# A change to a kernel

A Trainium2 kernel in raw Bass. Each change is traced through the code before it is run; then its result is given, and at the end why.

## The inputs

From the reference program:

~~~python
kernel_name = 'mk_vit_tower_d2_tok_img768_r4_b35e6d'
~~~

The reference program's inputs, by name, type and shape:

~~~text
x: float32 [16, 96, 96, 3]
L0_tok_W_proj: float32 [768, 192]
L0_tok_b_proj: float32 [192]
L0_tok_cls_token: float32 [1, 1, 192]
L0_tok_pos_embedding: float32 [37, 192]
L0_attn_ln1_g: float32 [192]
L0_attn_ln1_b: float32 [192]
L0_attn_Wq: float32 [192, 192]
L0_attn_bq: float32 [192]
L0_attn_Wk: float32 [192, 16]
L0_attn_bk: float32 [16]
L0_attn_Wv: float32 [192, 16]
L0_attn_bv: float32 [16]
L0_attn_ln2_g: float32 [192]
L0_attn_ln2_b: float32 [192]
L0_attn_Wg: float32 [192, 8]
L0_attn_bg: float32 [8]
L0_attn_W1: float32 [8, 192, 768]
L0_attn_b1: float32 [8, 768]
L0_attn_W2: float32 [8, 768, 192]
L0_attn_b2: float32 [8, 192]
L0_ffn_w1: float32 [192, 96]
L0_ffn_b1: float32 [96]
L0_ffn_w2: float32 [96, 8]
L0_ffn_b2: float32 [8]
L0_ffn_down_w: float32 [8, 192, 256]
L0_ffn_down_b: float32 [8, 256]
L0_ffn_up_w: float32 [8, 256, 192]
L0_ffn_gamma: float32 [192]
L0_ffn_beta: float32 [192]
L1_attn_w_qkv: float32 [192, 576]
L1_attn_w_proj: float32 [192, 192]
L1_attn_b_proj: float32 [192]
L1_attn_temperature: float32 [12, 1, 1]
L1_ffn_slots: float32 [64, 192]
L1_ffn_scale: float32 [64]
L1_ffn_fc1_weight: float32 [64, 192, 768]
L1_ffn_fc1_bias: float32 [64, 768]
L1_ffn_fc2_weight: float32 [64, 768, 192]
L1_ffn_fc2_bias: float32 [64, 192]
L1_ffn_norm_weight: float32 [192]
~~~

## The kernel

This version passes the check below. Parts that the changes do not touch are left out, as marked.

~~~python
from contextlib import ExitStack
import numpy as np
import concourse.bass as bass
from concourse import mybir
F32 = mybir.dt.float32
I32 = mybir.dt.int32
ALU = mybir.AluOpType
ACT = mybir.ActivationFunctionType
X = mybir.AxisListType.X
B, IMG, PATCH, CH = 16, 96, 16, 3
D = 192
KH = D // 2
KQ = D // 3
S = (IMG // PATCH) ** 2 + 1
NTOK = B * S
IPT = 3
TR = IPT * S
TT = -(-B // IPT)
NPAD = TR * TT
LAST = NTOK - (TT - 1) * TR
NH = NTOK // 2
HEADS, HD = 12, 16
HH = HEADS // 2
HW = HH * S
NE = 8
FF = 768
FT = FF // 128
DZ = 256
ZT = DZ // 128
SLOTS = 64
GS = 8
NG = SLOTS // GS
QP = GS // 2
# ... lines 34 to 39 left out
RT = 64
UNITS = (NTOK - 1) // RT
UR = 2 * RT
HOME = UNITS * RT
EARLY = 2
KA, KB = 128, D - 128
LEVELS = -(-(NTOK - RT) // RT)
# ... lines 47 to 59 left out
        lo, hi = CONSTS[name]
# ... lines 61 to 91 left out
def bcast(ap, axis, n):
    ap = ap.unsqueeze(axis)
    shape = list(ap.shape)
    shape[axis] = n
    return ap.broadcast_to(shape)
def vit_tower(nc, w, consts, out):
    with ExitStack() as ctx:
# ... lines 99 to 101 left out
        def sem(name):
            if name not in sems:
                sems[name] = ctx.enter_context(nc.semaphore(name))
            return sems[name]
        ps = ctx.enter_context(nc.psum_tensor("ps", [128, 8, 512], F32))
        fc1 = sb("fc1", [128, 2, QP * 3 * FF])
        fc2 = sb("fc2", [128, 2, GS * FT * D])
        fc1v = fc1[:, :, :].rearrange("p u (q c f) -> p u q c f", q=QP, c=3)
        fc2v = fc2[:, :, :].rearrange("p u (s m d) -> p u s m d", s=GS, m=FT)
        wa, wb = fc1[:, 1, :], fc2[:, 1, :]
        at = [0, 0]
        def carve(which, parts, n):
            lo = at[which]
            at[which] = lo + n
            assert at[which] <= QP * 3 * FF
            return (wa, wb)[which][0:parts, lo:lo + n]
        w1_cols = fc1[:, :, :].rearrange("p u n -> p (u n)")[:, 0:NE * 2 * FF]
        w1r = w1_cols.rearrange("p (e k f) -> p e k f", e=NE, k=2)
        w2_cols = fc2[:, 0, :]
        w2r = w2_cols.rearrange("p (e m d) -> p e m d", e=NE, m=FT)
        at[0] = NE * 2 * FF - QP * 3 * FF
        wproj = carve(0, 128, KT * D).rearrange("p (k d) -> p k d", k=KT)
        downr = carve(0, 128, 2 * 3 * DZ).rearrange("p (u c f) -> p u c f", u=2, c=3)
        upr = carve(0, 128, 2 * ZT * D).rearrange("p (u j d) -> p u j d", u=2, j=ZT)
        xin = carve(1, B * WP, PATCH * IMG * CH).rearrange("p (r v c) -> p r v c", r=PATCH, v=WP)
        patT = carve(1, 128, KT * B * 36).rearrange("p (k n) -> p k n", k=KT)
        at[1] = 0
        rep = carve(1, TR, IPT * TR).rearrange("p (r n) -> p r n", r=IPT)
        kblk = carve(1, KH, 2 * 2 * 2 * HW).rearrange("p (u c i n) -> p u c i n", u=2, c=2, i=2)
        vblk = carve(1, TR, 2 * 2 * 4 * 51).rearrange("p (u n c) -> p u n c", u=2, c=51)
        qT = carve(1, KH, 2 * NPAD).rearrange("p (c n) -> p c n", c=2)
        kT = carve(1, KH, 2 * NPAD).rearrange("p (c n) -> p c n", c=2)
        ob = carve(1, 128, 2 * D).rearrange("p (u d) -> p u d", u=2)
        at[1] = 0
        hT = carve(1, 128, (ZT + 1) * NPAD).rearrange("p (m n) -> p m n", m=ZT + 1)
        ohT = carve(1, 128, NPAD)
        xs = carve(1, UR, UNITS * D).rearrange("p (u d) -> p u d", u=UNITS)
        xk = carve(1, 128, 2 * 2 * UR).rearrange("p (v k n) -> p v k n", v=2, k=2)
        hs = carve(1, UR, FF)
        hk = carve(1, 128, FT * UR).rearrange("p (m n) -> p m n", m=FT)
        ys = carve(1, UR, UNITS * D).rearrange("p (u d) -> p u d", u=UNITS)
        zeros = carve(1, UR, D)
        krot, ktmp, kq = (carve(0, TR, TT * HD).rearrange("p (t d) -> p t d", t=TT) for _ in range(3))
        order = carve(1, TR, NCONST - NKEEP)
        before, ones = order[:, 0:TR], order[:, TR:2 * TR]
        level, tile_number = order[:, 2 * TR:2 * TR + LEVELS], order[0:1, 2 * TR + LEVELS:2 * TR + LEVELS + UNITS]
# ... lines 148 to 154 stand in the diff
        prow = carve(0, TR, TT * NE).rearrange("p (t e) -> p t e", t=TT)
        row_sum = carve(0, TR, TT)
        row_home = carve(0, TR, TT)
        row_place = carve(0, TR, TT)
        hot = carve(0, TR, EARLY * TT * UR).rearrange("p (v t n) -> p v t n", v=EARLY, t=TT)
        places = order[:, 2 * TR + LEVELS + UNITS:2 * TR + LEVELS + UNITS + EARLY * UR].rearrange("p (v n) -> p v n", v=EARLY)
        zT = (hT[:, 0:ZT, :], xs.rearrange("p u d -> p (u d)")[:, 0:ZT * NPAD].rearrange("p (m n) -> p m n", m=ZT))
        rT = hT[0:KH, ZT, :]
        cst = sb("cst", [128, NKEEP])
        def const(name, parts=128):
            lo, hi = CONSTS[name]
            return cst[0:parts, lo:hi]
        ident = const("ident")
# ... lines 168 to 187 left out
        m6 = sb("m6", [TR, 4, TT])
        sst = sb("sst", [SLOTS, 12])
        place = sb("place", [TR, TT], I32)
        tile_expert = sb("tile_expert", [1, UNITS], I32)
        xsorted = nc.dram_tensor("xsorted", (UNITS * UR, D), F32).ap()
        ysorted = nc.dram_tensor("ysorted", (HOME + NE * RT, D), F32).ap()
# ... lines 194 to 234 left out
        oh = share(TR, TT, NE)
# ... lines 236 to 241 left out
        comb = share(TR, TT, SLOTS)
        yg = share(128, 2, 3, QP, 32)
        hid = share(128, FF)
        hidT = share(128, FT, 2, 128)
        yslot = share(128, D)
        xe = share(TR, TT, GS, B)
        cmT = share(128, NPAD)
        mxd = share(SLOTS, 2, B)
        mxc = share(TR, 2, TT)
        disp = cmT[0:SLOTS, :]
        def load(eng, dst, src, name):
            eng.dma_start(dst, src).then_inc(sem(name), 16)
        def rowb(v, n):
            return v.unsqueeze(0).broadcast_to([n, v.shape[0]])
        w2d = w["L0_attn_W2"].rearrange("e (p m) d -> p e m d", m=FT)
        downd = w["L0_ffn_down_w"].rearrange("e (c p) f -> e p c f", c=3)
        upd = w["L0_ffn_up_w"].rearrange("e (p j) d -> e p j d", j=ZT)
        downbd = w["L0_ffn_down_b"].rearrange("e (p j) -> e p j", j=ZT)
        fc1d = w["L1_ffn_fc1_weight"].rearrange("(g q two) (p c) f -> g q (two p) (c f)", q=QP, two=2, c=3)
        fc1t = w["L1_ffn_fc1_weight"].rearrange("(g q two) (p c) f -> g c (two p) q f", q=QP, two=2, c=3)
        fc2d = w["L1_ffn_fc2_weight"].rearrange("(g s) (p m) d -> g s p (m d)", s=GS, m=FT)
# ... lines 263 to 265 left out
        def expert_loads(sp, lo, hi):
            wide = w["L0_attn_W1"][lo:hi].rearrange("e k f -> k e f")
            load(sp, w1r[:, lo:hi, 0], wide[0:KA], "ld_moe")
            load(sp, w1r[0:KB, lo:hi, 1], wide[KA:D], "ld_moe")
        def down_load(sp, u, e):
            for n in range(2):
                load(sp, downr[KQ * n:KQ * n + KQ, u], downd[e], f"ld_down_{u}")
            load(sp, downb[:, u], downbd[e], f"ld_down_{u}")
        def up_load(sp, u, e):
            load(sp, upr[:, u], upd[e], f"ld_up_{u}")
        def fc1_load(sp, u, q, g):
            load(sp, fc1[:, u, q * 3 * FF:(q + 1) * 3 * FF], fc1d[g, q], f"ld_fc1_{u}")
        def fc1_third(sp, u, c, g, q0=0, q1=QP):
            load(sp, fc1v[:, u, q0:q1, c, :], fc1t[g, c][:, q0:q1, :], f"ld_fc1_{u}")
        def fc2_load(sp, u, g, lo=0, hi=GS):
            for i in range(lo, hi):
                par, slot = i // QP, i % QP * 2 + i // QP
                load(sp, fc2[:, u, slot * FT * D:(slot + 1) * FT * D], fc2d[g, slot], f"ld_fc2_{u}_{par}")
# ... lines 284 to 289 stand in the diff
            load(sp, fb1[0:GS, u], fb1d[g], f"ld_fb1_{u}")
        def bias2_load(sp, u, g):
            load(sp, fb2[0:GS, u], fb2d[g], f"ld_fb2_{u}")
        patches = fc1[0:B * WP, 0, 0:WP * PDIM].rearrange("p (v f) -> p v f", v=WP)
# ... lines 294 to 302 left out
        def emb_in(m, n):
            return ps[0:KH, 4 + 2 * m + n, 0:288].rearrange("p (x b y) -> p b y x", x=3, b=B)
        def hid_out(k, par):
            return hidT[:, 3 * k:3 * k + 3, par, :].rearrange("p m (q two b) -> p m q two b", q=QP, two=2)[:, :, :, par, :]
        def hid_in(k, par):
            return ps[:, 3 + k, 0:384].rearrange("p (m q two b) -> p m q two b", m=3, q=QP, two=2)[:, :, :, par, :]
        NORM = {n: i for i, n in enumerate(("ln1", "ln2", "ffn", "ln3", "tok"))}
        ROOT = {n: i for i, n in enumerate(("ln1", "in0", "ln2", "slots", "ffn", "u", "ln3", "tok0", "tok"))}
        VARIANCE = {n: i for i, n in enumerate(("in0", "ln2", "slots", "ffn", "u", "ln3", "tok0"))}
        VARIANCE["ln1"] = VARIANCE["in0"]
        TURN = {n: i for i, n in enumerate(("ln1", "ln2", "ffn", "ln3", "tok"))}
        PAIRS = B // 2
# ... lines 315 to 319 left out
        def _(sp):
            load(sp, cst[:, :], consts[:, 0:NKEEP], "ld_cst")
            xd = w["x"].rearrange("b (v r) x c -> (b v) r (x c)", v=WP)
            for k in range(4):
                load(sp, xin[:, 4 * k:4 * k + 4].rearrange("p r v c -> p r (v c)"), xd[:, 4 * k:4 * k + 4], f"ld_x{k}")
                if k == 0:
                    load(sp, wproj[:], w["L0_tok_W_proj"].rearrange("(k p) d -> p k d", p=128), "ld_wproj")
            for i, n in enumerate(("ln1_g", "ln1_b", "ln2_g", "ln2_b")):
                for k in range(2):
                    load(sp, lnv[:, i, k:k + 1], w[f"L0_attn_{n}"][KH * k:KH * k + KH].unsqueeze(1), "ld_ln")
# ... lines 330 to 368 left out
            load(sp, w1r[KB:KB + 1, :, 1], w["L0_attn_b1"].unsqueeze(0), "ld_moe")
            sp.wait_ge(sem("scattered"), 16 * TT)
            for lo, hi, name in ((EARLY, EARLY + 1, "ld_xs_first"), (EARLY + 1, UNITS, "ld_xs_rest")):
                for u in range(2):
                    load(sp, xs[RT * u:RT * u + RT, lo:hi],
                         xsorted[HOME * u:HOME * u + HOME].rearrange("(k p) d -> p k d", p=RT)[:, lo:hi], name)
# ... lines 375 to 380 left out
            for p in range(UNITS):
                sp.wait_ge(sem("y_out"), p + 1)
                for u in range(2 if p < NE else 1):
                    load(sp, ysorted[HOME * u + RT * p:HOME * u + RT * p + RT], ys[RT * u:RT * u + RT, p], "st_sorted")
# ... lines 385 to 389 left out
            for q in range(QP):
# ... lines 391 to 393 left out
            for q in range(QP):
# ... lines 395 to 397 left out
            sp.wait_ge(sem("tp"), 3 * TURN["tok"] + 3)
            load(sp, ht_rows[:, :], fc1d[NG - 1, QP - 1], "ld_extra")
# ... lines 400 to 404 left out
            def refill(u, g, last=False):
                sp.wait_ge(sem("fc1_used"), g * 3 + 6)
                bias1_load(sp, u, g + 2)
                for q in range(QP - (last and u == 1)):
                    fc1_load(sp, u, q, g + 2)
# ... lines 410 to 415 stand in the diff
            sp.wait_ge(sem("fc1_used"), 4)
            bias1_load(sp, 0, 2)
            fc1_third(sp, 0, 0, 2)
# ... lines 419 to 421 left out
            for q0 in (0, QP // 2):
                fc1_third(sp, 0, 2, 2, q0, q0 + QP // 2)
# ... lines 424 to 426 left out
            refill(1, 1)
            with sp.Fori(1, NG // 2 - 2) as g2:
                for u in range(2):
# ... lines 430 to 435 stand in the diff
            for j in range(TT // 2):
                sp.wait_ge(sem("out_ready"), j + 1)
                n = 2 if j < TT // 2 - 1 else 1
                to = rows[2 * j * TR:(2 * j + n) * TR].rearrange("(t p) d -> p t d", p=TR)
                load(sp, to[0:even], h[0:even, 2 * j:2 * j + n, :], "stored")
                load(sp, to[even:TR], h[even:TR, 2 * j:2 * j + n, :], "stored")
            load(sp, rows[full:NTOK], h[0:LAST, TT - 1, :], "stored")
            sp.wait_ge(sem("stored"), 16 * (2 * (TT // 2) + 1))
        def embed(pe, mm, k):
            for v in range(2):
                pe.wait_ge(sem(f"patches_copied{v}"), k + 1)
            for m in range(2):
                for n in range(2):
                    ins = mm(ps[0:KH, 4 + 2 * m + n, 0:288], wproj[:, k, KH * m:KH * m + KH],
# ... lines 450 to 453 left out
        def _(pe):
            idn = ident
            def mm(o, l, r, start=True, stop=True, **k):
                return pe.matmul(o, l, r, start=start, stop=stop, **k)
            def keep_clock(bank, n):
                for _ in range(n):
                    mm(ps[:, bank, 0:384], ident, cst[:, 0:384])
            def to_features(name, src):
                for j in range(TT // 2):
                    for i in range(2):
                        tt = 2 * j + i
                        pe.wait_ge(sem("rows"), TT * NORM[name] + tt + 1)
# ... lines 466 to 469 left out
            def projection(j):
                pe.wait_ge(sem("o_cols"), PROJ_PAIRS[j])
                pe.wait_ge(sem("s_read"), PAIRS - 2 + j)
                for i in range(2):
                    tt = 2 * j + i
                    for k in range(2):
                        ins = mm(ps[0:TR, PROJ_BANK[j], D * i:D * i + D], xT[:, k, TR * tt:TR * tt + TR],
# ... lines 477 to 553 left out
            for k in range(KT):
# ... lines 555 to 565 left out
                if k >= 1:
                    embed(pe, mm, k - 1)
            embed(pe, mm, KT - 1)
# ... lines 569 to 575 left out
            keep_clock(7, 5)
# ... lines 577 to 579 left out
            for tt in range(TT):
                pe.wait_ge(sem("cols"), 3 * TURN["ln1"] + tt // 2 + 1)
                for k in range(2):
                    ins = mm(ps[0:TR, 3 + tt // 2, W3 * (tt % 2):W3 * (tt % 2) + W3],
# ... lines 584 to 586 left out
            keep_clock(7, 18)
            to_features("ln2", t)
            pe.wait_ge(sem("ld_small"), 16 * N_SMALL)
            for tt in range(TT):
                pe.wait_ge(sem("cols"), 3 * TURN["ln2"] + tt // 2 + 1)
                for k in range(2):
                    ins = mm(ps[0:TR, 6, NE * tt:NE * tt + NE], xT[:, k, TR * tt:TR * tt + TR], wg0[:, k, :],
                             k == 0, k == 1)
# ... lines 595 to 602 stand in the diff
            def pick(p):
                pe.wait_ge(sem("hot"), p + 1)
                if p >= 1:
                    pe.wait_ge(sem("xk"), p)
                for k in range(2):
                    n = (KA, KB)[k]
                    for tt in range(TT):
                        ins = mm(ps[0:n, 7, UR * k:UR * k + UR], t[:, tt, KA * k:KA * k + n], hot[:, p, tt, :],
                                 tt == 0, tt == TT - 1)
                ins.then_inc(sem("x_tp"), 1)
            def x_transposes(p):
                if p == EARLY:
                    pe.wait_ge(sem("ld_xs_first"), 32)
                if p == EARLY + 1:
                    pe.wait_ge(sem("ld_xs_rest"), 32)
                if p >= 1:
                    pe.wait_ge(sem("xk"), p)
                for k in range(2):
                    ins = pe.transpose(ps[0:(KA, KB)[k], 7, UR * k:UR * k + UR], xs[:, p, KA * k:KA * k + (KA, KB)[k]], idn)
                ins.then_inc(sem("x_tp"), 1)
            def up(p):
# ... lines 624 to 626 left out
                for n in range(2):
                    for k in range(2):
                        rows = (KA, KB + 1)[k]
                        ins = mm(ps[0:RT, n, 0:384], xk[0:rows, p % 2, k, 0:RT],
                                 w1_cols[0:rows, bass.ds(extra[p] * (2 * FF) + (FF * k + 384 * n), 384)], k == 0, k == 1)
                        if p < NE:
                            ins = mm(ps[RT:UR, n, 0:384], xk[0:rows, p % 2, k, RT:UR],
                                     w1r[0:rows, p, k, 384 * n:384 * n + 384], k == 0, k == 1)
                    ins.then_inc(sem("up_mm"), 1)
            def h_transposes(p):
                pe.wait_ge(sem("gelu"), 2 * p + 2)
                for n in range(2):
                    for m in range(3):
                        ins = pe.transpose(ps[:, 4 + n, 128 * m:128 * m + 128], hs[:, 3 * n + m:FF:FT], idn)
                    ins.then_inc(sem("h_tp"), 1)
            def down(p):
# ... lines 643 to 646 left out
                for m in range(FT):
                    ins = mm(ps[0:RT, 6, 0:D], hk[:, m, 0:RT],
                             w2_cols[:, bass.ds(extra[p] * (FT * D) + D * m, D)], m == 0, m == FT - 1)
                    if p < NE:
                        ins = mm(ps[RT:UR, 6, 0:D], hk[:, m, RT:UR], w2r[:, p, m, :], m == 0, m == FT - 1)
                ins.then_inc(sem("moe_y_mm"), 1)
            keep_clock(4, 5)
# ... lines 654 to 660 left out
            extra += [expert_of(5)]
            for p in range(UNITS):
                h_transposes(p)
                if p == 0:
# ... lines 665 to 675 stand in the diff
            ins.then_inc(sem("ohT_tp"), 1)
            pe.wait_ge(sem("ohT"), 2)
            pe.wait_ge(sem("ld_b2"), 16)
            for tt in range(TT):
                ins = mm(ps[0:TR, tt // 2, D * (tt % 2):D * (tt % 2) + D], ohT[:, TR * tt:TR * tt + TR], b2pad[:])
            ins.then_inc(sem("b2_mm"), 1)
            pe.wait_ge(sem("slots_rows"), 1)
            for c in range(2):
# ... lines 684 to 690 stand in the diff
                for i in range(2):
                    tt = 2 * j + i
                    pe.wait_ge(sem("rows"), TT * NORM["ffn"] + tt + 1)
                    for c in range(3):
# ... lines 695 to 697 left out
                ins.then_inc(sem("tp"), 1)
            pe.wait_ge(sem("cols"), 3 * TURN["ffn"] + 3)
            for c in range(3):
                for n in range(2):
# ... lines 702 to 712 stand in the diff
                                     x64[KQ * n:KQ * n + KQ, c, :], c == 0, c == 2)
                            if c == 2:
                                ins.then_inc(sem("ffn_z_mm"), 1)
            def expert_pair(e2, last):
                for u in range(2):
                    e = e2 * 2 + u
                    if not (last and u):
                        hidden(1 - u, e2 + u, e * 4 + 4)
                    pe.wait_ge(sem("ffn_z"), e * 4 + 4)
                    pe.wait_ge(sem(f"ld_up_{u}"), e2 * 16 + 16)
                    for tt in range(TT):
                        if tt >= 2:
                            pe.wait_ge(sem("ffn_y"), e * TT + tt)
                        else:
                            pe.wait_ge(sem("ffn_y"), e * TT + 1)
                        for j in range(ZT):
# ... lines 729 to 739 stand in the diff
            keep_clock(7, 11)
            to_features("ln3", t)
            pe.wait_ge(sem("cols"), 3 * TURN["ln3"] + 2)
            keys_queries(0, (0, 1))
            for tt in range(TT):
                pe.wait_ge(sem("cols"), 3 * TURN["ln3"] + tt // 2 + 1)
                for k in range(2):
                    ins = mm(ps[0:TR, 4 + tt // 2, D * (tt % 2):D * (tt % 2) + D], xT[:, k, TR * tt:TR * tt + TR],
# ... lines 748 to 754 left out
            for j in range(3):
                ins = mm(ps[0:TR, 5 + j, 0:2 * D], idn[0:TR, 0:TR],
                         h[:, 2 * j:2 * j + 2, :].rearrange("p a b -> p (a b)"), True, False, skip_group_check=True)
                if j < 2:
                    ins.then_inc(sem(("cm_tp", "fc1_used")[j]), (1, 3)[j])
            keep_clock(3, 5)
            to_features("tok", t)
            pe.wait_ge(sem("slT"), 1)
            for n in range(2):
                pe.wait_ge(sem("cols"), 3 * TURN["tok"] + n + 2)
                for k in range(2):
                    ins = mm(ps[SLOTS * n:SLOTS * n + SLOTS, n, 0:NH], slT[:, k, 0:SLOTS], xT[:, k, NH * n:NH * n + NH], k == 0, k == 1)
                ins.then_inc(sem("disp_mm"), 1)
            pe.wait_ge(sem("logits"), 2)
# ... lines 769 to 772 left out
            sel = const("sel")
            def hidden_bias(u, loads):
                pe.wait_ge(sem(f"ld_fb1_{u}"), loads)
                for n in range(2):
                    mm(ps[:, n, 0:384], sel, fb1[:, u, 384 * n:384 * n + 384], True, False, skip_group_check=True)
# ... lines 778 to 784 left out
            for c in range(3):
                for tt in range(TT):
                    n = IPT if tt < TT - 1 else 1
                    if c == 0:
                        pe.wait_ge(sem("dm"), tt // 2 + 1)
                    for par in range(2):
# ... lines 791 to 806 stand in the diff
                                ins = mm(ps[32 * q:32 * q + 32, n, 0:384], yg[:, u, c, q, :],
                                         weights[:, c, 384 * n:384 * n + 384], False, c == 2,
# ... lines 809 to 814 stand in the diff
                    ins.then_inc(sem("cm_tp"), 1)
                    pe.wait_ge(sem("hid"), g * 2 + 2)
                    pe.wait_ge(sem("cmT"), g * 2 + 2)
                    for m in range(FT):
                        ins = pe.transpose(ps[:, 3 + m // 3, 128 * (m % 3):128 * (m % 3) + 128], hid[:, m:FF:FT], idn)
                        if m % 3 == 2:
                            ins.then_inc(sem("hidT_tp"), 1)
                    pe.wait_ge(sem(f"ld_fb2_{u}"), g2 * 16 + 16)
                    mm(ps[:, 2, 0:D], sel, fb2[:, u], True, False, skip_group_check=True)
                    pe.wait_ge(sem("hidT"), g * 4 + 4)
                    for par in range(2):
# ... lines 826 to 831 stand in the diff
                                ins = mm(ps[32 * q:32 * q + 32, 2, 0:D], hidT[:, m, par, 32 * q:32 * q + 32],
                                         weights[:, m, :], False, m == FT - 1 and par == 1, skip_group_check=True)
                    ins.then_inc(sem("fc2_used"), 1)
                    if not (last and u):
                        hidden_bias(1 - u, (g2 + u) * 16 + 16)
                    pe.wait_ge(sem("yslot"), g + 1)
                    for tt in range(TT):
                        ins = mm(ps[0:TR, 5 + tt // 2, D * (tt % 2):D * (tt % 2) + D], cmT[:, TR * tt:TR * tt + TR],
                                 yslot[:], False, False, skip_group_check=True)
                        if last and u and tt % 2:
                            ins.then_inc(sem("combined"), 1)
            with pe.Fori(0, NG // 2 - 1) as g2:
                group_pair(g2, False)
            group_pair(NG // 2 - 1, True)
# ... lines 846 to 853 left out
        def _(dve):
            step = Steps(dve, "dve_step")
            def stats(src, done=0):
                for half in HALVES:
                    ins = None
                    for tt in half:
# ... lines 860 to 863 left out
                    for tt in half:
                        ins = dve.bn_aggr(mv[:, tt, :], st[:, tt, :])
                    ins.then_inc(sem("var"), 1)
            def normalise(name, src, dst, done=0, r=None):
                r = rs if r is None else r
                stats(src, done)
                for i, half in enumerate(HALVES):
                    dve.wait_ge(sem("var"), 2 * VARIANCE[name] + i + 1)
                    dve.wait_ge(sem("rstd"), 2 * ROOT[name] + i + 1)
                    for tt in half:
                        dve.tensor_scalar(dst[:, tt, :], src[:, tt, :], mv[:, tt, 0:1], r[:, tt:tt + 1],
                                          ALU.subtract, ALU.mult).then_inc(sem("rows"), 1)
                dve.wait_ge(sem("rows"), TT * NORM[name] + TT)
            def attention():
                def before(j):
# ... lines 879 to 887 left out
                def after(j):
# ... lines 889 to 940 left out
            half = HD // 2
            def table(name, lo, hi):
                return bcast(const(name, TR)[:, lo:hi], 1, TT)
            k0 = qkv[:, :, D:D + HD]
            dve.tensor_tensor(krot, k0, table("cos", 0, HD), ALU.mult)
            dve.tensor_tensor(ktmp[:, :, 0:half], k0[:, :, half:HD], table("sin", 0, half), ALU.mult)
            step(dve.tensor_tensor(ktmp[:, :, half:HD], k0[:, :, 0:half], table("sin", half, HD), ALU.mult))
# ... lines 948 to 950 left out
            dve.tensor_tensor(kq[:, :, 0:half], kq[:, :, 0:half], ktmp[:, :, half:HD], ALU.add)
            step(dve.tensor_tensor(kq[:, :, half:HD], kq[:, :, half:HD], ktmp[:, :, 0:half], ALU.add))
            q4 = heads(t[:], HEADS)
            step(dve.tensor_tensor(q4, heads(qkv[:, :, 0:D], HEADS), bcast(kq, 2, HEADS), ALU.mult))
            step(dve.tensor_reduce(s0[:, 0], q4, X, ALU.add))
# ... lines 956 to 958 left out
            step(dve.tensor_scalar(s0[:, 1], s0[:, 0], float(HEADS), None, ALU.mult))
            step(dve.reciprocal(s0[:, 1], s0[:, 1]))
            step(dve.scalar_tensor_tensor(out=s0[:, 0], in0=s0[:, 0], scalar=float(HEADS), in1=s0[:, 1],
# ... lines 962 to 976 left out
            first_max(lg, oh[:])
            dve.tensor_scalar(oh[:, TT - 1, :], oh[:, TT - 1, :], const("valid", TR), None, ALU.mult)\
                .then_inc(sem("onehot"), 1)
            dve.wait_ge(sem("onehot"), 1)
            dve.wait_ge(sem("ld_order"), 16)
            step(dve.tensor_tensor(prow, oh[:], bcast(home, 1, TT), ALU.mult))
            step(dve.tensor_reduce(row_home, prow, X, ALU.add))
# ... lines 984 to 1006 stand in the diff
            dve.tensor_scalar(tile_expert[:], owned, float(NE - 1), None, ALU.min)\
                .then_inc(sem("tile_expert"), 1)
            step(dve.tensor_reduce(row_sum, prow, X, ALU.add))
            dve.tensor_tensor(place[:], row_sum, row_home, ALU.add).then_inc(sem("place"), 1)
            step(dve.tensor_tensor(row_place, row_sum, row_home, ALU.add))
            for p in range(EARLY):
                dve.tensor_tensor(hot[:, p], bcast(places[:, p], 1, TT), bcast(row_place, 2, UR), ALU.is_equal)\
                    .then_inc(sem("hot"), 1)
            step(dve.tensor_tensor(dmask[:], bcast(const("eye"), 1, HEADS), bcast(temp[:], 2, S), ALU.mult))
            step(dve.tensor_scalar(dmask[:], dmask[:], -1.0, 1.0, ALU.mult, ALU.add))
            for p in range(UNITS):
# ... lines 1018 to 1021 left out
            def expert_pair(e2, last):
                for u in range(2):
                    e = e2 * 2 + u
# ... lines 1025 to 1028 left out
                    for tt in range(TT):
# ... lines 1030 to 1033 left out
                        if last and u and tt:
# ... lines 1035 to 1065 left out
            dve.tensor_tensor(lg[:], lg[:], bcast(m6[:, 0, :], 2, NE), ALU.subtract).then_inc(sem("router_sub"), 1)
# ... lines 1067 to 1082 left out
            dve.tensor_tensor(gate[:], oh[:], bcast(m6[:, 1, :], 2, NE), ALU.mult).then_inc(sem("ffn_y"), 1)
# ... lines 1084 to 1118 left out
            for i, half in enumerate(HALVES):
                dve.wait_ge(sem("rstd"), 2 * ROOT["tok"] + i + 1)
                lo, hi = half[0], half[-1] + 1
                step(dve.scalar_tensor_tensor(out=rs3[:, lo:hi], in0=rs2[:, lo:hi], scalar=1e5, in1=m6[:, 3, lo:hi],
                                              op0=ALU.mult, op1=ALU.min))
                for tt in half:
                    dve.tensor_scalar(t[:, tt, :], a[:, tt, :], rs3[:, tt:tt + 1], None, ALU.mult)\
                        .then_inc(sem("rows"), 1)
            dve.wait_ge(sem("rows"), TT * NORM["tok"] + TT)
# ... lines 1128 to 1131 left out
            dve.wait_ge(sem("soft_zero"), 1)
            def by_image(ap):
                return ap.rearrange("p (b s) -> p b s", s=S)
            for n in range(2):
                dve.wait_ge(sem("logits"), n + 1)
                ins = dve.tensor_reduce(mxd[:, 0, 8 * n:8 * n + 8], by_image(hid[0:SLOTS, NH * n:NH * n + NH]), X, ALU.max)
# ... lines 1138 to 1144 left out
            step(dve.tensor_reduce(mxc[:, 0, :], cps, X, ALU.max))
            dve.wait_ge(sem("disp_exp"), 1)
            dd = by_image(disp[:, 0:NTOK])
            step(dve.tensor_reduce(mxd[:, 0, :], dd, X, ALU.add))
            step(dve.reciprocal(mxd[:, 1, :], mxd[:, 0, :]))
            dve.tensor_tensor(dd, dd, bcast(mxd[:, 1, :], 2, S), ALU.mult).then_inc(sem("disp"), 1)
            dve.tensor_tensor(comb[:], cps, bcast(mxc[:, 0, :], 2, SLOTS), ALU.subtract).then_inc(sem("comb_sub"), 1)
            dve.wait_ge(sem("disp_tp"), 1)
            for j in range(TT // 2):
                tiles = slice(2 * j, 2 * j + 2)
                dve.tensor_tensor(dmt[:, tiles],
                                  bcast(ps[0:TR, 4, 0:TT * SLOTS].rearrange("p (t s) -> p t s", t=TT)[:, tiles], 2, IPT),
                                  bcast(bcast(const("vmask", TR), 1, 2), 3, SLOTS), ALU.mult).then_inc(sem("dm"), 1)
            dve.wait_ge(sem("comb_exp"), 1)
            step(dve.tensor_reduce(mxc[:, 0, :], comb[:], X, ALU.add))
            step(dve.reciprocal(mxc[:, 1, :], mxc[:, 0, :]))
            dve.tensor_tensor(comb[:], comb[:], bcast(mxc[:, 1, :], 2, SLOTS), ALU.mult).then_inc(sem("comb"), 1)
# ... lines 1162 to 1168 stand in the diff
                dve.wait_ge(sem("hidT_tp"), g * 2 + 1)
                for par in range(2):
                    dve.tensor_copy(hid_out(0, par), hid_in(0, par)).then_inc(sem("hidT"), 1)
                dve.wait_ge(sem("fc2_used"), g + 1)
# ... lines 1173 to 1179 left out
        def _(act):
# ... lines 1181 to 1198 left out
            def attention():
                def values(j):
# ... lines 1201 to 1203 left out
                    for x in range(IPT):
                        ins = act.activation(
                            vblk[:, j % 2, :, 17 * x:17 * x + HD],
                            ps[0:TR, 7, 0:2 * D].rearrange("p (g n) -> p g n", g=8)[:, :, HD * x:HD * x + HD],
                            ACT.Identity, scale=const("vmask", TR)[:, x:x + 1])
# ... lines 1209 to 1249 left out
            for tt in range(TT):
                ins = act.activation(a[:, tt, :], h[:, tt, :], ACT.Identity, scale=rs[:, tt:tt + 1],
                                     bias=m6[:, 1, tt:tt + 1])
            ins.then_inc(sem("s0_exp"), 1)
# ... lines 1254 to 1259 stand in the diff
                    act.wait_ge(sem("up_mm"), 2 * p - 2)
                for k in range(2):
                    n = (KA, KB)[k]
                    ins = act.activation(xk[0:n, p % 2, k, :], ps[0:n, 7, UR * k:UR * k + UR], ACT.Identity,
                                         scale=lnx[0:n, 0, k:k + 1], bias=lnx[0:n, 1, k:k + 1])
# ... lines 1265 to 1279 stand in the diff
            for j in range(TT // 2):
                act.wait_ge(sem("tp"), 3 * TURN["ffn"] + j + 1)
                for n in range(2):
# ... lines 1283 to 1285 left out
                    at_, to = lo - 2 * TR * j, lo - NH * n
                    act.activation(x64[KQ * n:KQ * n + KQ, 0:2, to:to + hi - lo],
                                   ps[0:KQ, j, 0:4 * TR].rearrange("p (c n) -> p c n", c=2)[:, :, at_:at_ + hi - lo],
                                   ACT.Copy)
                    ins = act.activation(x64[KQ * n:KQ * n + KQ, 2, to:to + hi - lo],
                                         ps[0:KQ, 3 + j, at_:at_ + hi - lo], ACT.Copy)
                ins.then_inc(sem("cols"), 1)
            act.wait_ge(sem("router_mm"), 1)
            for n in range(2):
                act.activation(rT[:, NH * n:NH * n + NH], ps[0:KH, 6 + n, 0:NH], ACT.Gelu, bias=b1s[:, 0:1])\
                    .then_inc(sem("router_h"), 1)
            def hidden(u, e2, e):
                act.wait_ge(sem(f"ld_down_{u}"), e2 * 48 + 48)
                for q in range(2 * ZT):
                    act.wait_ge(sem("ffn_z_mm"), e * 4 + (q + 1))
                    act.activation(zT[u][:, q // 2, NH * (q % 2):NH * (q % 2) + NH], ps[:, q, 0:NH], ACT.Gelu,
                                   bias=downb[:, u, q // 2:q // 2 + 1]).then_inc(sem("ffn_z"), 1)
            hidden(0, 0, 0)
            act.wait_ge(sem("router_sub"), 1)
            act.activation(lg[:], lg[:], ACT.Exp).then_inc(sem("router_exp"), 1)
            with act.Fori(0, NE // 2 - 1) as e2:
                hidden(1, e2, e2 * 2 + 1)
                hidden(0, e2 + 1, e2 * 2 + 2)
            hidden(1, NE // 2 - 1, NE - 1)
# ... lines 1310 to 1312 left out
            for tt in range(TT):
                act.wait_ge(sem("centred"), tt + 1)
                act.activation(t[:, tt, :], a[:, tt, :], ACT.Square, accum_out=m6[:, 2, tt:tt + 1])\
                    .then_inc(sem("squares"), 1)
            columns("tok")
            act.wait_ge(sem("soft_zero"), 1)
            for n in range(2):
                act.wait_ge(sem("disp_mm"), n + 1)
                act.activation(hid[0:SLOTS, NH * n:NH * n + NH], ps[SLOTS * n:SLOTS * n + SLOTS, n, 0:NH], ACT.Copy)\
                    .then_inc(sem("logits"), 1)
            act.wait_ge(sem("disp_sub"), 1)
            act.activation(disp[:, 0:NTOK], disp[:, 0:NTOK], ACT.Exp).then_inc(sem("disp_exp"), 1)
            act.wait_ge(sem("comb_sub"), 1)
            act.activation(comb[:], comb[:], ACT.Exp).then_inc(sem("comb_exp"), 1)
# ... lines 1327 to 1333 stand in the diff
                    act.activation(hid[:, 384 * n:384 * n + 384], ps[:, n, 0:384], ACT.Gelu).then_inc(sem("hid"), 1)
                act.wait_ge(sem("cm_tp"), g + 2)
                act.activation(cmT[:, 3 * TR:NPAD], ps[:, 4, 0:3 * TR], ACT.Copy).then_inc(sem("cmT"), 1)
                act.wait_ge(sem("hidT_tp"), g * 2 + 2)
                for par in range(2):
                    act.activation(hid_out(1, par), hid_in(1, par), ACT.Copy).then_inc(sem("hidT"), 1)
        @block.gpsimd
        def _(pool):
            step = Steps(pool, "pool_step")
            def root(out_, factors, name):
                for i, half in enumerate(HALVES):
                    lo, hi = half[0], half[-1] + 1
# ... lines 1346 to 1349 left out
                    pool.tensor_tensor(out_[:, lo:hi], ve[:, lo:hi], const("mhalf", TR)[:, lo:hi], ALU.pow)\
                        .then_inc(sem("rstd"), 1)
            def slots_root():
                pool.wait_ge(sem("var"), 2 * VARIANCE["slots"] + 2)
                step(pool.tensor_scalar(sst[:, 11:12], sst[:, 9:10], float(D), None, ALU.mult))
                step(pool.tensor_tensor(sst[:, 10:11], sst[:, 11:12], const("mhalf", SLOTS)[:, 0:1], ALU.pow))
                pool.tensor_scalar(sst[:, 10:11], sst[:, 10:11], 1e5, None, ALU.min).then_inc(sem("rstd"), 2)
            def keys():
                for j in range(B // 2):
                    pool.wait_ge(sem("qk1"), 2 if j < B // 4 else 6)
                    if j >= 2:
                        pool.wait_ge(sem("s_mm"), j - 1)
                    for i in range(2):
                        b = 2 * j + i
                        for c in range(2):
                            ins = pool.tensor_tensor(kblk[:, j % 2, c, i, :].rearrange("p (x n) -> p x n", x=HH),
                                                     bcast(kT[:, c, S * b:S * b + S], 1, HH),
                                                     bcast(const("kmask", KH), 2, S), ALU.mult)
# ... lines 1368 to 1372 left out
            pool.memset(fb2[:], 0.0).then_inc(sem("pads_zero"), 1)
            pool.wait_ge(sem("ld_cst"), 16)
            twice = (1.0 + LN_EPS, LN_EPS * LN_EPS, ALU.mult, ALU.add)
# ... lines 1376 to 1382 stand in the diff
            pool.memset(hT[:, :, NTOK:NPAD], 0.0).then_inc(sem("h_pads"), 1)
            root(rs, plus, "ln2")
            slots_root()
# ... lines 1386 to 1391 left out
            pool.wait_ge(sem("st_sorted"), 16 * (UNITS + NE))
# ... lines 1393 to 1400 left out
            pool.tensor_copy(vblk[:].rearrange("p u n (x c) -> p (u n) x c", x=IPT)[:, :, :, HD],
                             bcast(const("vmask", TR), 1, 16)).then_inc(sem("v_ones"), 1)
            pool.tensor_copy(rep.rearrange("p r (x n) -> p r x n", x=IPT),
                             bcast(const("ident", TR)[:, 0:TR].rearrange("p (r n) -> p r n", r=IPT), 2, IPT))\
                .then_inc(sem("rep"), 1)
            keys()
            root(rs2, twice, "tok0")
            for half in HALVES:
                lo, hi = half[0], half[-1] + 1
# ... lines 1410 to 1430 stand in the diff
                                                 bcast(comb[:, tt, bass.ds(g * GS, GS)], 2, B),
                                                 bcast(const("bmask", TR)[:, B * tt:B * tt + B], 1, GS), ALU.mult)
                    ins.then_inc(sem("xe"), 1)
# ... lines 1434 to 1440 left out
def kernel(**inputs):
# ... lines 1442 to 1452 left out
    out = nc.dram_tensor("out", (B, S, D), F32, kind="ExternalOutput").ap()
# ... lines 1454 to 1456 left out
~~~

## The check

Each version is built for the chip and then run in the instruction-level simulator with its race detector on. The run must end, and the outputs must be finite and agree with the reference within bounds. A version can fail by a data race, a semaphore race, a deadlock, NaN or inf, wrong values, a read of memory that it has not written, or a refusal by the build. The simulator fills memory that was never written with NaN and refuses most reads of bytes that still belong to an earlier tile.

## Change 1, to the kernel above

~~~diff
--- before.py
+++ after.py
@@ -148,7 +148,7 @@
         home, shift = order[:, NCONST - NKEEP - 2 * NE:NCONST - NKEEP - NE], order[:, NCONST - NKEEP - NE:]
         count = carve(0, TR, NE * LEVELS).rearrange("p (e l) -> p e l", e=NE)
         ntile = carve(0, TR, 4 * NE).rearrange("p (n e) -> p n e", n=4)
-        run = carve(0, TR, (TT + 1) * NE).rearrange("p (t e) -> p t e", t=TT + 1)
+        total = carve(0, TR, NE)
         below = carve(0, TR, NE * NE).rearrange("p (a b) -> p a b", a=NE)
         owner = carve(0, 1, UNITS * NE).rearrange("p (t e) -> p t e", t=UNITS)
         owned = carve(0, 1, UNITS)
@@ -284,6 +284,7 @@
         fc1x = ht_rows[:, :].rearrange("p (c f) -> p c f", c=3)
         fc2x = {slot: rows[:, 0:FT * D].rearrange("p (m d) -> p m d", m=FT)
                 for slot, rows in ((GS - 2, xT_rows), (GS - 1, a_rows), (GS - 3, dmt_rows))}
+        HF = FT * D // 2
         def fc2x_load(sp, slot):
             load(sp, fc2x[slot].rearrange("p m d -> p (m d)"), fc2d[NG - 2, slot], "ld_extra")
         def bias1_load(sp, u, g):
@@ -410,6 +411,8 @@
                 sp.wait_ge(sem("fc2_used"), g + 1)
                 bias2_load(sp, u, g + 2)
                 for par in range(2):
+                    if last and u and par:
+                        break
                     for q in range(QP):
                         if not (last and u == 0 and 2 * q + par in fc2x):
                             fc2_load(sp, u, g + 2, par * QP + q, par * QP + q + 1)
@@ -430,6 +433,10 @@
                     refill(u, g2 * 2 + u)
             for u in range(2):
                 refill(u, NG - 4 + u, True)
+            for lo in (0, HF):
+                for q in range(QP):
+                    at_ = (2 * q + 1) * FT * D + lo
+                    load(sp, fc2[:, 1, at_:at_ + HF], fc2d[NG - 1, 2 * q + 1][:, lo:lo + HF], "ld_fc2_1_1")
             full = (TT - 1) * TR
             rows = out.rearrange("b s d -> (b s) d")
             even = 96
@@ -595,8 +602,12 @@
             ins.then_inc(sem("gate_mm"), 1)
             pe.wait_ge(sem("ld_order"), 16)
             pe.wait_ge(sem("onehot"), 1)
-            mm(ps[0:TR, 5, 0:TT * NE], ones, oh[:].rearrange("p t e -> p (t e)")).then_inc(sem("total_mm"), 1)
-            ins = mm(ps[0:TR, 6, TT * NE:2 * TT * NE], before, oh[:].rearrange("p t e -> p (t e)"))
+            onehot = oh[:].rearrange("p t e -> p (t e)")
+            mm(ps[0:TR, 5, 0:TT * NE], ones, onehot).then_inc(sem("total_mm"), 1)
+            ins = mm(ps[0:TR, 6, TT * NE:2 * TT * NE], before, onehot, True, True, skip_group_check=True)
+            for back in range(1, TT):
+                ins = mm(ps[0:TR, 6, (TT + back) * NE:2 * TT * NE], ones, onehot[:, 0:(TT - back) * NE], False,
+                         True, skip_group_check=True)
             ins.then_inc(sem("count_mm"), 1)
             def expert_of(p):
                 return pe.value_load(tile_expert[0:1, p:p + 1], min_val=0, max_val=NE - 1)
@@ -665,11 +676,13 @@
                     extra += [expert_of(6), expert_of(7)]
                 if p == 1:
                     extra += [expert_of(8)]
-                if p + 2 < UNITS:
+                if 1 <= p < UNITS - 2:
                     x_transposes(p + 2)
                 if p + 1 < UNITS:
                     up(p + 1)
                 down(p)
+                if p == 0:
+                    x_transposes(EARLY)
             for tt in range(TT):
                 ins = pe.transpose(ps[0:NE, 7 if tt < 4 else 3, TR * (tt % 4):TR * (tt % 4) + TR], oh[:, tt, :],
                                    idn[0:TR, 0:TR])
@@ -684,7 +697,7 @@
                 ins = pe.transpose(ps[0:KH, 7, SLOTS * c:SLOTS * c + SLOTS], slots[:, KH * c:KH * c + KH],
                                    idn[0:SLOTS, 0:SLOTS])
             ins.then_inc(sem("slots_tp"), 1)
-            keep_clock(4, 17)
+            keep_clock(4, 21)
             pe.wait_ge(sem("b2_added"), 1)
             pe.wait_ge(sem("slT"), 1)
             for j in range(TT // 2):
@@ -702,11 +715,11 @@
                     ins = mm(ps[0:KH, 6 + n, 0:NH], w1s[KQ * n:KQ * n + KQ, c, :], x64[KQ * n:KQ * n + KQ, c, :],
                              c == 0, c == 2)
             ins.then_inc(sem("router_mm"), 1)
-            def hidden(u, e2, after):
+            def hidden(u, e2, after, parts=range(ZT)):
                 pe.wait_ge(sem(f"ld_down_{u}"), e2 * 48 + 48)
                 if after is not None:
                     pe.wait_ge(sem("ffn_z"), after)
-                for j in range(ZT):
+                for j in parts:
                     for c in range(3):
                         for n in range(2):
                             ins = mm(ps[:, 2 * j + n, 0:NH], downr[KQ * n:KQ * n + KQ, u, c, j:DZ:ZT],
@@ -729,11 +742,12 @@
                             ins = mm(ps[0:TR, 4 + tt % 2, 0:D], zT[u][:, j, TR * tt:TR * tt + TR], upr[:, u, j, :],
                                      j == 0, j == ZT - 1)
                         ins.then_inc(sem("ffn_y_mm"), 1)
-            hidden(0, 0, None)
+            hidden(0, 0, None, (0,))
             pe.wait_ge(sem("router_h"), 2)
             for tt in range(TT):
                 ins = mm(ps[0:TR, 6, NE * tt:NE * tt + NE], rT[:, TR * tt:TR * tt + TR], w2s[:])
             ins.then_inc(sem("logits_mm"), 1)
+            hidden(0, 0, None, (1,))
             with pe.Fori(0, NE // 2 - 1) as e2:
                 expert_pair(e2, False)
             expert_pair(NE // 2 - 1, True)
@@ -791,16 +805,15 @@
                         ins = mm(ps[64 * par:64 * par + 64, 2 + c, 96 * tt:96 * tt + 32 * n],
                                  a[:, tt, c:D:3], dmt[:, tt, 0:n, par:SLOTS:2])
                 ins.then_inc(sem("y_mm"), 1)
-            pe.wait_ge(sem("y_copied"), 6)
             def group_pair(g2, last):
                 for u in range(2):
                     g = g2 * 2 + u
-                    pe.wait_ge(sem("yg"), g + 1)
                     first_elsewhere, second_elsewhere = last and u == 1, last and u == 0
                     pe.wait_ge(sem(f"ld_fc1_{u}"), g2 * 16 * QP + 16 * (QP - first_elsewhere))
                     if second_elsewhere:
                         pe.wait_ge(sem("ld_extra"), 16 * (1 + len(fc2x)))
                     for c in range(3):
+                        pe.wait_ge(sem("yg"), g2 * 6 + (u * 3 + c + 1))
                         for n in range(2):
                             for q in range(QP):
                                 weights = fc1x if first_elsewhere and q == QP - 1 else fc1v[:, u, q]
@@ -809,6 +822,8 @@
                                          skip_group_check=True)
                         ins.then_inc(sem("fc1_used"), 1)
                     pe.wait_ge(sem("xe"), g + 1)
+                    for half in range(2):
+                        pe.wait_ge(sem(f"y_copied{half}"), 3)
                     for tt in range(TT):
                         ins = pe.transpose(ps[:, 3 + tt // 3, TR * (tt % 3):TR * (tt % 3) + TR],
                                            xe[:, tt].rearrange("p s b -> p (s b)"), idn[0:TR, 0:TR])
@@ -826,6 +841,8 @@
                         own = QP - sum(slot % 2 == par for slot in fc2x) if second_elsewhere else QP
                         pe.wait_ge(sem(f"ld_fc2_{u}_{par}"), g2 * 16 * QP + 16 * own)
                         for m in range(FT):
+                            if last and u and par and m == FT // 2:
+                                pe.wait_ge(sem("ld_fc2_1_1"), g2 * 16 * QP + 32 * QP)
                             for q in range(QP):
                                 slot = 2 * q + par
                                 weights = fc2x[slot] if second_elsewhere and slot in fc2x else fc2v[:, u, slot]
@@ -984,23 +1001,20 @@
             step(dve.scalar_tensor_tensor(out=row_home[:, TT - 1:TT], in0=row_home[:, TT - 1:TT], scalar=-1.0,
                                           in1=const("valid", TR), op0=ALU.add, op1=ALU.add))
             dve.wait_ge(sem("total_mm"), 1)
-            step(dve.tensor_copy(run[:, 1:TT + 1], ps[0:TR, 5, 0:TT * NE].rearrange("p (t e) -> p t e", t=TT)))
-            for tt in range(2, TT + 1):
-                step(dve.tensor_tensor(run[:, tt], run[:, tt], run[:, tt - 1], ALU.add))
-            step(dve.tensor_tensor(count, bcast(run[:, TT], 2, LEVELS), bcast(level, 1, NE), ALU.is_gt))
+            step(dve.tensor_reduce(total, ps[0:TR, 5, 0:TT * NE].rearrange("p (t e) -> p e t", t=TT), X, ALU.add))
+            step(dve.tensor_tensor(count, bcast(total, 2, LEVELS), bcast(level, 1, NE), ALU.is_gt))
             step(dve.tensor_reduce(ntile[:, 0, :], count, X, ALU.add))
             step(dve.tensor_tensor(below, bcast(ntile[:, 0, :], 1, NE),
                                    const("lower", TR).rearrange("p (a b) -> p a b", a=NE), ALU.mult))
             step(dve.tensor_reduce(ntile[:, 1, :], below, X, ALU.add))
             dve.tensor_tensor(ntile[:, 2, :], ntile[:, 0, :], ntile[:, 1, :], ALU.add)
-            dve.scalar_tensor_tensor(out=ntile[:, 3, :], in0=ntile[:, 1, :], scalar=float(RT), in1=shift,
-                                     op0=ALU.mult, op1=ALU.add)
+            step(dve.scalar_tensor_tensor(out=ntile[:, 3, :], in0=ntile[:, 1, :], scalar=float(RT), in1=shift,
+                                          op0=ALU.mult, op1=ALU.add))
             dve.wait_ge(sem("count_mm"), 1)
-            step(dve.tensor_tensor(run[:, 0:TT], run[:, 0:TT],
-                                   ps[0:TR, 6, TT * NE:2 * TT * NE].rearrange("p (t e) -> p t e", t=TT), ALU.add))
-            step(dve.scalar_tensor_tensor(out=prow, in0=run[:, 0:TT], scalar=float(RT),
-                                          in1=bcast(ntile[:, 3, :], 1, TT), op0=ALU.is_ge, op1=ALU.mult))
-            step(dve.tensor_tensor(prow, prow, run[:, 0:TT], ALU.add))
+            rank = ps[0:TR, 6, TT * NE:2 * TT * NE].rearrange("p (t e) -> p t e", t=TT)
+            step(dve.scalar_tensor_tensor(out=prow, in0=rank, scalar=float(RT), in1=bcast(ntile[:, 3, :], 1, TT),
+                                          op0=ALU.is_ge, op1=ALU.mult))
+            step(dve.tensor_tensor(prow, prow, rank, ALU.add))
             dve.tensor_tensor(owner, bcast(tile_number, 2, NE), bcast(ntile[0:1, 2, :], 1, UNITS), ALU.is_ge)
             step(dve.tensor_tensor(prow, prow, oh[:], ALU.mult))
             step(dve.tensor_reduce(owned, owner, X, ALU.add))
@@ -1162,7 +1176,7 @@
             for c in range(3):
                 dve.wait_ge(sem("y_mm"), c + 1)
                 dve.tensor_copy(ycmp[0:64, c], ps[0:64, 2 + c, :].rearrange("p (b j) -> p j b", b=B))\
-                    .then_inc(sem("y_copied"), 1)
+                    .then_inc(sem("y_copied0"), 1)
             with dve.Fori(0, NG) as g:
                 dve.wait_ge(sem("cm_tp"), g + 2)
                 dve.tensor_copy(cmT[:, 0:3 * TR], ps[:, 3, 0:3 * TR]).then_inc(sem("cmT"), 1)
@@ -1254,6 +1268,7 @@
             act.wait_ge(sem("s0_sub"), 1)
             act.activation(s0[:, 0], s0[:, 0], ACT.Exp, scale=HD ** -0.5).then_inc(sem("s0_exp"), 1)
             columns("ln2", 2)
+            act.activation(m6[0:1, 3, 0:1], ident[0:1, 0:1], ACT.Gelu)
             def x_features(p):
                 act.wait_ge(sem("x_tp"), p + 1)
                 if p >= 2:
@@ -1265,15 +1280,25 @@
                 ins.then_inc(sem("xk"), 1)
             act.wait_ge(sem("xk_ones"), 1)
             act.wait_ge(sem("ld_lnx"), 64)
-            x_features(0)
-            x_features(1)
-            for p in range(UNITS):
+            def gelus(p):
                 for n in range(2):
                     act.wait_ge(sem("up_mm"), 2 * p + n + 1)
                     act.activation(hs[:, 384 * n:384 * n + 384], ps[:, n, 0:384], ACT.Gelu).then_inc(sem("gelu"), 1)
+            def hidden_columns(p):
                 act.wait_ge(sem("h_tp"), 2 * p + 1)
                 act.activation(hk[:, 0:3, :].rearrange("p m n -> p (m n)"), ps[:, 4, 0:384], ACT.Copy)\
                     .then_inc(sem("hk0"), 1)
+            x_features(0)
+            gelus(0)
+            x_features(1)
+            hidden_columns(0)
+            gelus(1)
+            x_features(2)
+            hidden_columns(1)
+            x_features(3)
+            for p in range(2, UNITS):
+                gelus(p)
+                hidden_columns(p)
                 if p + 2 < UNITS:
                     x_features(p + 2)
             act.wait_ge(sem("h_pads"), 1)
@@ -1327,7 +1352,7 @@
             for c in range(3):
                 act.wait_ge(sem("y_mm"), c + 1)
                 act.activation(ycmp[64:128, c], ps[64:128, 2 + c, :].rearrange("p (b j) -> p j b", b=B), ACT.Copy)\
-                    .then_inc(sem("y_copied"), 1)
+                    .then_inc(sem("y_copied1"), 1)
             with act.Fori(0, NG) as g:
                 act.wait_ge(sem("fc1_used"), g * 3 + 6)
                 for n in range(2):
@@ -1376,7 +1401,6 @@
             root(rs2, twice, "ln1")
             root(rs, plus, "in0")
             pool.wait_ge(sem("emb_cols"), 4)
-            pool.memset(run[:, 0], 0.0)
             pool.memset(zeros, 0.0).then_inc(sem("zeros"), 1)
             pool.memset(xk[:], 1.0).then_inc(sem("xk_ones"), 1)
             pool.memset(ohT[:], 0.0)
@@ -1410,21 +1434,23 @@
                 pool.wait_ge(sem("squares"), hi)
                 pool.tensor_tensor(m6[:, 3, lo:hi], m6[:, 2, lo:hi], const("mhalf", TR)[:, lo:hi], ALU.pow)\
                     .then_inc(sem("rstd"), 1)
+            pool.wait_ge(sem("rows"), TT * NORM["tok"] + TT)
             pool.memset(hid[0:SLOTS, NTOK:NPAD], 0.0)
-            pool.memset(cmT[:], 0.0)
-            pool.memset(hidT[:], 0.0).then_inc(sem("soft_zero"), 1)
-            pool.wait_ge(sem("comb"), 1)
-            pool.wait_ge(sem("y_copied"), 6)
+            pool.memset(cmT[:], 0.0).then_inc(sem("soft_zero"), 1)
+            pool.wait_ge(sem("logits"), 2)
+            pool.memset(hidT[:], 0.0)
             with pool.Fori(0, NG // 2) as g2:
                 for u in range(2):
                     g = g2 * 2 + u
                     pool.wait_ge(sem("fc1_used"), g2 * 6 + 3)
                     for c in range(3):
-                        ins = pool.tensor_tensor(
+                        for half in range(2):
+                            pool.wait_ge(sem(f"y_copied{half}"), c + 1)
+                        pool.tensor_tensor(
                             yg[:, u, c].rearrange("p q (two b) -> p q two b", two=2),
                             bcast(ycmp[:, c, bass.ds(g * QP, QP), :], 2, 2),
-                            bcast(bcast(const("pmask"), 1, QP), 3, B), ALU.mult)
-                    ins.then_inc(sem("yg"), 1)
+                            bcast(bcast(const("pmask"), 1, QP), 3, B), ALU.mult).then_inc(sem("yg"), 1)
+                    pool.wait_ge(sem("comb"), 1)
                     pool.wait_ge(sem("cm_tp"), g + 1)
                     for tt in range(TT):
                         ins = pool.tensor_tensor(xe[:, tt],
~~~

### Trace

1. Hunks in order.
- `run` becomes `total`.
- `HF = FT*D//2`.
- `refill` breaks at `last and u and par`.
- Eight half loads are issued on `ld_fc2_1_1`.
- The count matmuls accumulate in bank 6.
- `x_transposes(2)` moves behind `down(0)`.
- `keep_clock(4, 17)` becomes 21.
- `hidden` gets `parts`; its second part follows the logits matmuls.
- `yg` is counted per c.
- `y_copied` splits into two names, and its PE wait moves.
- A mid-loop wait on `ld_fc2_1_1` is added.
- DVE ranks are taken from PSUM.
- ACT is reordered, with a dummy Gelu into `m6`.
- The Pool memsets and the `comb` wait move.

2. Sizes: B=16 and IPT=3 give TT=6 and TR=111. NE=8, UNITS=9, NG=8, QP=4, FT=6, D=192, HF=576, which is three m blocks of 192.

3. `total`, [111, 8], replaces a [111, 56] carve, so the region only shrinks. DVE writes it with `tensor_reduce(total, ps[0:TR, 5, 0:48] ... "p e t")` after `total_mm`, before `count` reads it. There is one PSUM input and the reduction is along the free axis. The removed `memset(run[:, 0])` has no printed reader left.

4. Count matmuls: the first writes bank 6 columns 48:96 with start true. Back=1 adds `onehot[:, 0:40]` to 56:96, and back=5 adds `onehot[:, 0:8]` to 88:96. Tile t thus receives `before` for itself plus the totals of tiles 0 to t-1, which is the old running value. Does start true hurt the gate logits in columns 0:48? It clears bits and not data, and those sums are finished. PE waits `onehot` first, so DVE has left bank 6. The DVE rank reads wait for `count_mm`, attached to the last matmul, and each has one PSUM input (`rank`) beside SBUF ones. Values agree.

5. `ntile[:, 3]` is now inside `step`, so its reader has a wait. `ntile[:, 2]` is written one instruction earlier on the same engine, and several stepped instructions separate it from `owner`. The next printed PE write to bank 6 is `down(0)`, behind `pick`, which waits for `hot`; `hot` comes after the rank reads.

6. Could the ACT and PE reorder deadlock? ACT runs x_features(0), gelus(0), x_features(1), hidden_columns(0), gelus(1), x_features(2), hidden_columns(1), x_features(3). PE trip 0 does h_transposes(0) (gelu 2), up(1), down(0), then x_transposes(2), which waits xk 2, met by x_features(1). ACT's gelus(1) needs up_mm 4 from up(1), with no need for x_transposes(2). x_features(2) needs x_tp 3 and up_mm 2. Trip 1: h_transposes(1) needs gelu 4, then x_transposes(3) needs xk 3, given by x_features(2). ACT then waits h_tp 3, already issued by PE. In a middle trip, p=4, x_transposes(6) needs xk 6, from x_features(5) at the end of ACT's trip 3. At p=8 neither side has further transposes. The wait lines of `up` and `down` are left out. No printed cycle appears.

7. `hk` overwrite: hidden_columns(1) waits h_tp 3, and h_transposes(1) follows down(0) on PE, where matmuls complete in order. `hs` overwrite by gelus(1) waits on up(1), also behind h_transposes(0). Both close.

8. The dummy Gelu writes one `m6[0, 3, 0]` value. The later printed Pool write of `m6[:, 3]` waits for `squares`, which ACT increments much later. Closed as far as printed.

9. `hidden` parts: (0,) fills banks 0 and 1, logits fill bank 6, (1,) fills banks 2 and 3. ACT waits for `ffn_z_mm` 1 to 4 in the same order, after its two `router_h` increments. PE waits only for `router_h` in between, so progress holds.

10. `yg`: Pool adds 1 per c, six per g2. PE wait `g2*6 + (u*3+c+1)` gives 1,2,3,4,5,6 at g2=0 and ends at 24 on g2=3. Pool reuse of `yg[:, u]` waits fc1_used `g2*6+3`, covering group g-2 after the initial 3. `y_copied0` is raised by DVE alone and `y_copied1` by ACT alone, so Pool's `c + 1` names specific copies. PE takes both at 3 before the transposes into banks 3 and 4; before that, fc1 uses banks 0 and 1.

11. Pool: the `hidT` memset follows `logits` 2 and precedes `yg` and `xe` on Pool. Writers of `hidT` follow `hidT_tp`, which PE issues after `xe` g+1; each core serves its share in order, so completion of `xe` covers the memset. The `comb` wait still stands before the `comb` reads.

12. Final fc2 loads. Earlier `ld_fc2_1_1` gets 64 per filling: groups 1, 3 and 5 give 192. `refill(1, 5, True)` waits `fc2_used` 6, so group 5 is finished, loads par 0 and breaks. Then `for lo in (0, HF): for q in range(QP)` issues eight DMAs on `ld_fc2_1_1`, 128 more, final value 320. No SP wait stands between the lo=0 four and the lo=HF four.

13. PE at g2=3, u=1, par=1 waits `g2 * 16 * QP + 16 * own` = 192+64 = 256, then reads columns m=0..2, the lo=0 halves of slots 1, 3, 5, 7. At m=3 it waits 192+128 = 320, which needs all eight and is sound.

14. Is 256 tied to the first four? All eight can be in flight together, and each adds 16 in per-engine steps. The Trainium skill's DMA page says completion is not FIFO per issuing engine, and that two in-flight DMAs sharing one semaphore let a threshold pass before the earlier one has landed. So 256 can be met by, say, three lo=0 halves plus one lo=HF half, or by a mixture of engine increments. Does anything else order the lo=0 halves before the read? `ld_fc2_1_0` concerns other transfers, and `fc2_used` 6 only shows that group 5's reads are done, so no.

15. Contrast with the other loads: `ld_xs_first` and `ld_xs_rest` are separate names, as are par 0 and par 1, and other printed waits on fc1 and fc2 loads count everything issued. This is the printed partial wait inside a batch.

16. Ranking: arithmetic and deadlock checks close. The 256 wait can be satisfied by different increments regardless of timing, with an unordered read of `fc2` behind it. The forecast is a semaphore race on `ld_fc2_1_1`, with a data race as its consequence.

Verdict before the run: it fails with a semaphore race (chance of passing: 8 in 100).

### Result

The version failed with a semaphore race.

~~~text
SemaphoreRace: PE (I-2639) waits for semaphore $138 ld_fc2_1_1 >= 256, which can be met by SP (I-328) (incremented it to 208), SP (I-329) (incremented it to 224), SP (I-330) (incremented it to 240), SP (I-331) (incremented it to 256) and also by SP (I-332) (incremented it to 272), SP (I-333) (incremented it to 288), SP (I-334) (incremented it to 304), SP (I-335) (incremented it to 320): on hardware the wait may pass after either.
~~~

## Trying a fix

Step 14 found this fault. SP I-328 to I-331 are the lo=0 loads that reach 256 in issue order; I-332 to I-335 are the lo=HF loads. Both batches raise `ld_fc2_1_1`, so PE I-2639 cannot tell them apart. The late halves need their own semaphore.

~~~diff
--- before.py
+++ after.py
@@ -434,8 +434,8 @@
             for u in range(2):
                 refill(u, NG - 4 + u, True)
-            for lo in (0, HF):
+            for lo, name in ((0, "ld_fc2_1_1"), (HF, "ld_fc2_late")):
                 for q in range(QP):
                     at_ = (2 * q + 1) * FT * D + lo
-                    load(sp, fc2[:, 1, at_:at_ + HF], fc2d[NG - 1, 2 * q + 1][:, lo:lo + HF], "ld_fc2_1_1")
+                    load(sp, fc2[:, 1, at_:at_ + HF], fc2d[NG - 1, 2 * q + 1][:, lo:lo + HF], name)
             full = (TT - 1) * TR
             rows = out.rearrange("b s d -> (b s) d")
@@ -843,5 +843,5 @@
                         for m in range(FT):
                             if last and u and par and m == FT // 2:
-                                pe.wait_ge(sem("ld_fc2_1_1"), g2 * 16 * QP + 32 * QP)
+                                pe.wait_ge(sem("ld_fc2_late"), 16 * QP)
                             for q in range(QP):
                                 slot = 2 * q + par
~~~

`ld_fc2_1_1` now ends at 192 + 64 = 256, so its last wait needs all four lo=0 loads. `ld_fc2_late` gets 4 * 16 = 64, and the wait before m=3 needs all of it. The half split and both waits stay. One more semaphore is used, which should fit. The larger risk is a second fault behind the first, in the moved Pool memsets or the reordered ACT and PE work, whose shared regions rest on left-out lines. Chance of passing: 86 in 100.

The patched version passed the check.

The patched version passed, so no other fault in the change stops this check; it was not run on a chip. The patch cures the fault: each awaited part now has its own full count, 256 and 64. It gives up one more semaphore and no overlap, and adds no order among the eight loads. The printed lines show no other place to mend. The moved memsets and the ACT and PE reordering were not tested alone.

## Why change 1 failed

The deciding rule is in the Trainium skill's page on DMA: completion is not FIFO per issuing engine, and DMAs in flight on one semaphore can let a threshold pass before the earlier one has landed. Before the change, `refill` put only the four whole rows of par 1 on `ld_fc2_1_1`, so the wait counted everything issued there.

A chip would be exposed too: the page records stale reads from this pattern, here likely group 5's weights in those columns (not run).

The trace in hindsight. The forecast before the first run was right. Steps 12 to 14 decided it. The 192 of step 12 rested in part on a left-out initial load, and the message's first value, 208, confirms it.

Two statements are false if taken literally. The first is in step 6: "At p=8 neither side has further transposes". PE still runs `h_transposes(8)`; only `x_transposes` has ended, with its last call in trip p=6. The deadlock conclusion is unaffected. The second is in step 9: "PE waits only for `router_h` in between". The second call of `hidden` begins with its own wait for `ld_down_0` >= 48; the first call has already met that value, so progress still holds.

Steps 4, 6 and 8 lean partly on left-out lines. The first result alone does not settle them, but the patched version keeps those changes and passes.

To carry over. When a batch of DMAs is split so that a consumer can start after its first part, check every wait that counts only some of the DMAs on one semaphore. Each increment that it does not count must be ordered after the wait, or after the increments that it counts. Where neither holds, as between these eight loads, the separately awaited part needs its own semaphore, or such an order has to be added.
